# A change to a kernel

A Trainium2 kernel in raw Bass. Each change is traced through the code before it is run; then its result is given, and at the end why.

## The inputs

From the reference program:

~~~python
kernel_name = 'mk_metaformer_d2_conv_nchw96_r2_c54151'
~~~

The reference program's inputs, by name, type and shape:

~~~text
x: float32 [16, 48, 64, 64]
L0_conv_dw_w: float32 [4, 48, 1, 3, 3]
L0_conv_dw_b: float32 [4, 48]
L0_conv_pw_w: float32 [4, 48, 48, 1, 1]
L0_conv_pw_b: float32 [4, 48]
L0_conv_router_w: float32 [4, 48]
L0_conv_router_b: float32 [4]
L0_ffn_W1: float32 [192, 48]
L0_ffn_b1: float32 [192]
L0_ffn_W2: float32 [48, 192]
L0_ffn_b2: float32 [48]
L1_conv_ln_w: float32 [48]
L1_conv_ln_b: float32 [48]
L1_conv_in_w: float32 [4, 192, 48]
L1_conv_conv_w: float32 [4, 96, 4]
L1_conv_conv_b: float32 [4, 96]
L1_conv_xp_w: float32 [4, 38, 96]
L1_conv_dt_w: float32 [4, 96, 6]
L1_conv_dt_b: float32 [4, 96]
L1_conv_A_log: float32 [4, 96, 16]
L1_conv_Dp: float32 [4, 96]
L1_conv_out_w: float32 [4, 48, 96]
L1_ffn_W1: float32 [192, 48]
L1_ffn_b1: float32 [192]
L1_ffn_W2: float32 [48, 192]
L1_ffn_b2: float32 [48]
~~~

## The kernel

This version passes the check below. Parts that the changes do not touch are left out, as marked.

~~~python
from contextlib import ExitStack
import numpy as np
import concourse.bass as bass
from concourse import mybir
F32 = mybir.dt.float32
F16 = mybir.dt.float16
BF16 = mybir.dt.bfloat16
F8 = mybir.dt.float8e5
ALU = mybir.AluOpType
ACT = mybir.ActivationFunctionType
AXX = mybir.AxisListType.X
B, C, H, W = 16, 48, 64, 64
R = 2 * C
PX = H * W
PAIRS = B // 2
CH = 512
NCH = PX // CH
ROWS = CH // W
E = 4
TAPS = 9
HP = H + 2
HID = 4 * C
GRP = 32
GB = 4
NG = GRP // GB
ST = GRP * 2
QH = H // 2
L = QH * QH
DI = 2 * C
NS = 16
KC = 4
PADL = KC - 1
DG = 128 // NS
G = DI // DG
BLK = 32
NB = DI // BLK
GPB = BLK // DG
QUADS = 4
UNITS = 2 * QUADS
TRIO = 3
DBC = 3
COPIES = 2
DAS = 3
PRS = 4
XSW = L + 2
PE_XI, PE_Z, PE_DT = 0, 2, 3
ACT_SILU, ACT_DT, ACT_SOFT, ACT_P0, ACT_P1 = 1, 3, 4, 7, 8
DVE_DELTA = 5
POOL_U, POOL_R, POOL_P2 = 5, 6, 7
SP_SHIFT, SP_BC, SP_B, SP_DL, SP_C = 5, 6, 7, 8, 10
SP_P0, SP_P1, SP_P2 = 10, 11, 11
S_GATE, S_SKIP, S_OUT = 1, 4, 8
ACT_TAPS, DVE_TAPS, PE_TAPS = (0, 1, 2), (3, 4, 5), (6, 7, 8)
LN_DEPTH = 4
ARENA = 31400
WS = KC + 3
SM = TAPS + 2
def program(nc, a):
    ctx = ExitStack()
    def sb(name, shape, dt=F32):
        return ctx.enter_context(nc.sbuf_tensor(name, shape, dt))
    def sem(name):
        return ctx.enter_context(nc.semaphore(name))
    with ctx:
        ident = sb("ident", [128, 128])
        centre = sb("centre", [R, R])
        average = sb("average", [R, R])
        pool_mask = sb("pool_mask", [R, R])
        dct_t = sb("dct_t", [128, 128])
        dct_i = sb("dct_i", [128, 128])
        sel_centre = sb("sel_centre", [128, 128])
        spread = sb("spread", [R, GPB, 128], BF16)
        gather = sb("gather", [128, GPB, BLK])
        tab_small = sb("tab_small", [R, E, SM])
        tab_pw = sb("tab_pw", [R, E, R])
        router_w = sb("router_w", [R, E])
        router_b = sb("router_b", [R, E])
        rank = sb("rank", [R, E])
        eps = sb("eps", [128, 3])
        w1 = sb("w1", [R, 2, 3, 128], F8)
        w2 = sb("w2", [128, 2, 3, R], F8)
        b1q = sb("b1q", [128, 2, 2], F8)
        b2q = sb("b2q", [R, 2], F8)
        b1 = sb("b1", [128, 2, 2])
# ... lines 85 to 111 left out
        top = [0]
        def cut(rows, n, dt=F32, at=None):
            if at is None:
                at = top[0]
                top[0] += n
            v = arena[0:rows, at:at + n]
            return v if dt == F32 else v.bitcast(dt)
# ... lines 119 to 128 left out
        xq8 = cut(R, 2 * CH // 4, F8).rearrange("p (b n) -> p b n", b=2)
        hf = cut(128, 2 * 3 * CH // 2, F16).rearrange("p (b n) -> p b n", b=2)
        hr = cut(128, 2 * 3 * CH // 2, F16).rearrange("p (b n) -> p b n", b=2)
        h8 = cut(128, 2 * 3 * CH // 4, F8).rearrange("p (b n) -> p b n", b=2)
        yf = cut(R, 2 * CH // 2, F16).rearrange("p (b n) -> p b n", b=2)
        yb = cut(R, 2 * CH // 2, F16).rearrange("p (b n) -> p b n", b=2)
        assert top[0] <= ARENA
        top[0] = 0
        w1f = cut(R, 2 * 3 * 128).rearrange("p (l b m) -> p l b m", l=2, b=3)
        w2f = cut(128, 2 * 3 * R).rearrange("p (l b m) -> p l b m", l=2, b=3)
        b1f = cut(128, 4).rearrange("p (l b) -> p l b", l=2)
        b2f = cut(R, 2)
        spread_in = cut(R, GPB * 128).rearrange("p (r m) -> p r m", r=GPB)
        xp_dt = cut(6, QUADS * DI).rearrange("p (q d) -> p q d", q=QUADS)
        dt_w = cut(6, QUADS * DI).rearrange("p (q d) -> p q d", q=QUADS)
        a_log = cut(128, QUADS * G).rearrange("p (q g) -> p q g", q=QUADS)
        a_exp = cut(128, QUADS * G).rearrange("p (q g) -> p q g", q=QUADS)
        wi_raw = cut(R, QUADS * 3 * DI).rearrange("p (q j d) -> p q j d", q=QUADS, j=3)
        cw = cut(R, QUADS * 3 * DI).rearrange("p (q j d) -> p q j d", q=QUADS, j=3)
        top[0] = 0
        two_of = lambda t: t.rearrange("p (i n) -> p i n", i=2)
        xs = cut(R, 2 * XSW).rearrange("p (i n) -> p i n", i=2)
        xi = two_of(cut(DI, 2 * L))
        sz = two_of(cut(DI, 2 * L))
        yz = two_of(cut(DI, 2 * L))
        sp = cut(R, 2 * NB * L // 2, BF16).rearrange("p (i b n) -> p i b n", i=2, b=NB)
        bmat = two_of(cut(128, 2 * L))
        cmat = two_of(cut(128, 2 * L))
        at_delta = top[0]
        delta = cut(DI, L)
        bc_rows = arena[DI:128, at_delta:at_delta + L]
        soft = cut(DI, L)
        u = soft
        parts = [cut(DI, L // 2, BF16) for _ in range(3)]
        dbc = cut(128, DBC * L).rearrange("p (b n) -> p b n", b=DBC)
        da = cut(128, DAS * L).rearrange("p (b n) -> p b n", b=DAS)
        hs = two_of(cut(128, 2 * L))
        pr = cut(128, PRS * L).rearrange("p (b n) -> p b n", b=PRS)
        assert top[0] <= ARENA, top[0]
        ps = ctx.enter_context(nc.psum_tensor("ps", [128, 8, 512], F32))
        def two(b, rows=128):
            return ps[0:rows, b:b + 2, :].rearrange("p b n -> p (b n)")
        const_in = sem("const_in")
        setup_dve = sem("setup_dve")
        setup_pe = sem("setup_pe")
        setup_act = sem("setup_act")
# ... lines 175 to 212 left out
        xi_ps = sem("xi_ps")
        z_ps = sem("z_ps")
        xi_ready = sem("xi_ready")
        sz_ready = sem("sz_ready")
        dt_ready = sem("dt_ready")
        bc_evac = sem("bc_evac")
        bc_out = sem("bc_out")
        b_in = sem("b_in")
        c_in = sem("c_in")
        soft_act = sem("soft_act")
        delta_ready = sem("delta_ready")
        delta_out = sem("delta_out")
        dbc_in = [sem("dbc_in0"), sem("dbc_in1"), sem("dbc_in2")]
        u_ready = sem("u_ready")
        part0 = sem("part0")
        rest1 = sem("rest1")
        part1 = sem("part1")
        part2 = sem("part2")
        sp_in = [sem("sp_in0"), sem("sp_in1")]
        taps_step = sem("taps_step")
        prods_ready = sem("prods_ready")
        first_taps = sem("first_taps")
        conv_done = sem("conv_done")
        mo_copied = sem("mo_copied")
        ubc_ready = sem("ubc_ready")
        da_ready = sem("da_ready")
        bu_ready = sem("bu_ready")
        h_ready = sem("h_ready")
        pr_ready = sem("pr_ready")
        y_acc = sem("y_acc")
        yz_ready = sem("yz_ready")
        mo_ready = sem("mo_ready")
        loads = [
            (ident[:], "ident"), (centre[:], "centre"), (average[:], "average"),
            (pool_mask[:], "pool_mask"), (dct_t[:], "dct_t"), (dct_i[:], "dct_i"),
            (sel_centre[:], "sel_centre"), (spread_in, "spread"), (gather[:], "gather"),
            (tab_small[:], "tab_small"), (tab_pw[:], "tab_pw"), (router_w[:], "router_w"),
            (router_b[:], "router_b"), (rank[:], "rank"), (eps[:], "eps"), (w1f, "w1"),
            (w2f, "w2"), (b1f, "b1"), (b2f, "b2"), (ln_wb[:], "ln_wb"), (xp_dt, "xp_dt"),
            (dt_w, "dt_w"), (a_log, "a_log"), (small_all[:], "small"),
            (wdt_all[:, :, DI:], "xp_bc"), (wi_raw, "wi_raw"), (cw, "conv_bc"), (wo[:], "wo"),
        ]
        CONST_IN = 16 * len(loads)
        ONE = 1
        T_IN, C_COL, T_ROW, C_ROW, T_NORM, T_OUT, C_INVH, T_BACK, C_INVW = range(9)
        NCR = GRP * R // 512
        SIZE = {s: NG for s in range(9)}
        SIZE[C_ROW] = NCR
        BY_ACT = [T_IN, C_COL, T_ROW, C_ROW, T_NORM, C_INVH, T_BACK]
        PS_PAIR = sum(SIZE.values())
        ACT_PAIR = sum(SIZE[s] for s in BY_ACT)
        def ps_before(s):
            return sum(SIZE[t] for t in range(s))
        def act_before(s):
            return sum(SIZE[t] for t in BY_ACT if t < s)
        IN_ORDER = (NG // 2,) + tuple(c for c in range(NG) if c != NG // 2)
        centre_ps = ps[:, NG // 2, GB * R:(GB + 1) * R]
        (D_SUMS, D_MASKED, _, D_CENTRED2, _, D_VAR2, D_NORMED2, _) = range(1, 9)
        A_SQUARE = 1
        (A_LOG_V, A_LOG_S, A_RSTD, A_ROOT, A_SQUARE2, _, A_LOG2, A_RSTD2) = range(NG + 1, NG + 9)
        LN_DVE, LN_ACT = 8, NG + 8
        CHAIN = 38
        SPL = 16 * 3 * NB
        XSL = 16 * 2
        def flat(t):
            return t.rearrange("p g r -> p (g r)")
        def image(t):
            return t.rearrange("p (h w) -> p h w", w=W)
        def tap_source(t, k):
            dy, dx = divmod(k, 3)
            return padded[:, t * ROWS + dy:t * ROWS + dy + ROWS, dx:dx + W]
        def scan_stage(prep, first, step, last):
            for slot in range(G):
                prep(slot, 0)
            first()
            for v in range(UNITS):
                for m in range(G):
                    step(v, m)
                    if v + 1 < UNITS:
                        prep(m, v + 1)
            last()
        def after(v, m, k):
            n = v * G + m + k
            return divmod(n, G)
        def settled(eng):
            eng.nop(nofuse=True)
        block = ctx.enter_context(nc.Block())
        @block.sync
        def _(sync):
# ... lines 302 to 307 left out
            def pair(p, last):
                def shifted(v):
                    q, i = divmod(v, 2)
                    if v >= 2:
                        sync.wait_ge(z_ps, 2 * (p * UNITS + v - 1))
                    for h in range(2):
                        sync.dma_start(xs[h * C:(h + 1) * C, i, PADL - h:XSW],
                                       xq[i * C:(i + 1) * C, q * L:q * L + XSW - PADL + h]).then_inc(xs_in[i], 16)
                def spread_delta(v, m):
                    n = p * UNITS * G + v * G + m
                    b, r = m % TRIO, m // TRIO
                    g = b * GPB + r
                    if m == 0:
                        sync.wait_ge(delta_out, (p * UNITS + v + 1) * 16 * COPIES)
                        settled(sync)
                    if v or m >= DBC:
                        sync.wait_ge(da_ready, n - DBC + 1)
                    sync.dma_start(dbc[:, m % DBC, :],
                                   a["dl"][v % 2][g * DG:(g + 1) * DG].rearrange("d c (o n) -> (d c) o n", o=1)
                                   .broadcast_to([DG * COPIES, NS // COPIES, L])).then_inc(dbc_in[m % DBC], 16)
                def prep(slot, v):
                    V = p * UNITS + v
                    q, i = divmod(v, 2)
                    if slot == SP_SHIFT and v + 1 < UNITS and v >= 1:
                        shifted(v + 1)
                    if slot == SP_BC:
                        sync.wait_ge(bc_evac, V + 1)
                        sync.dma_start(a["bc"][i], bc_rows).then_inc(bc_out, 16)
                    if slot == SP_B:
                        sync.wait_ge(bc_out, (V + 1) * 16)
                        settled(sync)
                        if v >= 2:
                            sync.wait_ge(bu_ready, (V - 1) * G)
                        sync.dma_start(bmat[:, i, :], a["bc"][i][0:NS, :].rearrange("(o s) n -> o s n", o=1)
                                       .broadcast_to([DG, NS, L])).then_inc(b_in, 16)
                    if slot == SP_DL:
                        sync.wait_ge(delta_ready, V + 1)
                        for c in range(COPIES):
                            sync.dma_start(a["dl"][i][:, c, :], delta).then_inc(delta_out, 16)
                    if slot == SP_C:
                        if v >= 2:
                            sync.wait_ge(pr_ready, (V - 1) * G)
                        sync.dma_start(cmat[:, i, :], a["bc"][i][NS:2 * NS, :].rearrange("(o s) n -> o s n", o=1)
                                       .broadcast_to([DG, NS, L])).then_inc(c_in, 16)
                    for k, at, done in ((0, SP_P0, part0), (1, SP_P1, part1), (2, SP_P2, part2)):
                        if slot == at:
                            sync.wait_ge(done, V + 1)
                            for b in range(NB):
                                sync.dma_start(sp[k * BLK:(k + 1) * BLK, i, b, :],
                                               parts[k][b * BLK:(b + 1) * BLK, :]).then_inc(sp_in[i], 16)
                def first():
                    for m in range(DBC):
                        spread_delta(0, m)
                def step(v, m):
                    w, k = after(v, m, DBC)
                    if w < UNITS:
                        spread_delta(w, k)
                sync.wait_ge(xs_zero, p + 1)
                sync.wait_ge(pix_act, p * ACT_PAIR + act_before(C_INVH))
                shifted(0)
                shifted(1)
                scan_stage(prep, first, step, lambda: None)
# ... lines 370 to 381 left out
        def _(pe):
            pe.wait_ge(const_in, CONST_IN)
            for q in range(QUADS):
                mm = pe.matmul(ps[0:DI, q, 0:DI], xp_dt[:, q, :], dt_w[:, q, :], start=True, stop=True)
            mm.then_inc(setup_pe, 1)
            pe.wait_ge(setup_dve, 1)
            def norm_mean(n, j, src, depth, first):
                if not (first and j < depth):
                    pe.wait_ge(normed, n - depth + 1)
                pe.matmul(ps[0:R, j % depth, :], centre[:], src[:, j * CH:(j + 1) * CH],
                          start=True, stop=True).then_inc(centred, 1)
            def norm_var(n, j, depth, first):
                pe.wait_ge(squared, n + 1)
                if not (first and j < depth):
                    pe.wait_ge(logged, n - depth + 1)
                pe.matmul(ps[0:R, depth + j % depth, :], average[:], sq[:, j % depth, :],
                          start=True, stop=True).then_inc(averaged, 1)
            def ffn(p, layer, chunk_ready):
                n0 = p * 3 * NCH + (1 + layer) * NCH
                f0 = p * 2 * NCH + layer * NCH
                for t in range(NCH + 3):
# ... lines 403 to 407 left out
                    if 0 <= t - 2 < NCH:
# ... lines 409 to 415 left out
                        for b in range(3):
                            mm = pe.matmul(ps[:, 4 + b, :], w1[:, layer, b, :], xq8[:, j % 2, :],
                                           start=True, stop=True)
                        mm.then_inc(fc1_ready, 1)
                    if 0 <= t - 3 < NCH:
                        j = t - 3
# ... lines 422 to 425 left out
                        for b in range(3):
                            mm = pe.matmul(ps[0:R, 7, :], w2[:, layer, b, :],
                                           h8[:, j % 2, b * CH:(b + 1) * CH],
                                           start=(b == 0), stop=(b == 2))
                        mm.then_inc(fc2_ready, 1)
            def turn(src, rows_in, rows_out, ready):
                for c in range(NG):
                    ready(c)
                    for g in range(GB):
                        mm = pe.transpose(ps[0:rows_out, c, g * rows_in:(g + 1) * rows_in],
                                          src(c * GB + g), ident[0:rows_in, 0:rows_in])
                    mm.then_inc(pix_ps, 1)
            def transform(src, mat, ready):
                for c in range(NG):
                    ready(c)
                    for g in range(GB):
                        mm = pe.matmul(ps[0:R, c, g * 128:(g + 1) * 128], src(c * GB + g), mat[:],
                                       start=True, stop=True)
                    mm.then_inc(pix_ps, 1)
            with pe.Fori(0, PAIRS) as p:
                pe.wait_ge(x_in, (p + 1) * 16)
# ... lines 447 to 455 left out
                pe.matmul(ps[0:R, 4, 0:E], pool_lhs[:], router_w[:], start=True,
                          stop=True).then_inc(logits_ready, 1)
                pe.wait_ge(expert_ready, p + 1)
                for t in range(NCH + 2):
                    if t < NCH:
                        if t >= 4:
                            pe.wait_ge(conv_done, p * NCH + t - 3)
                        for k in PE_TAPS:
                            mm = pe.matmul(ps[0:R, t % 4, :], diag[:, k, :], tap_source(t, k),
                                           start=(k == PE_TAPS[0]), stop=(k == PE_TAPS[-1]))
                        mm.then_inc(conv_ready, 1)
                    if t >= 2:
                        j = t - 2
# ... lines 469 to 471 left out
                        pe.matmul(ps[0:R, 4 + j % 4, :], pw_gated[:], gel[:, j % 2, :],
                                  start=True, stop=True).then_inc(pw_ready, 1)
                pe.wait_ge(conv_done, (p + 1) * NCH)
                ffn(p, 0, lambda t: pe.wait_ge(mixed, p * NCH + t + 1))
                pe.wait_ge(normed, p * 3 * NCH + 2 * NCH)
                pe.wait_ge(hf_ready, p * 2 * NCH + NCH)
                for n, c in enumerate(IN_ORDER):
                    pe.wait_ge(ffn_done, p * 2 * NCH + c + 1 + ONE)
                    for g in range(GB):
                        px = (c * GB + g) * 128
                        mm = pe.matmul(ps[:, c, g * R:(g + 1) * R], x[:, px:px + 128], centre[:],
                                       start=True, stop=True)
                    mm.then_inc(pix_ps, 1)
                    if n == 1:
                        pe.wait_ge(ln_act, p * LN_ACT + A_SQUARE)
                        pe.matmul(centre_ps, sel_centre[:], pix[:, GRP // 2, :], start=True,
                                  stop=True).then_inc(cen_ps, 1)
                def by_half(step):
                    def ready(c):
                        if c % (NG // 2) == 0:
                            pe.wait_ge(ln_dve, p * LN_DVE + step + c // (NG // 2))
                    return ready
                def all_by_act(stage):
                    def ready(c):
                        if c == 0:
                            pe.wait_ge(pix_act, p * ACT_PAIR + act_before(stage))
                    return ready
                transform(lambda g: pix[:, g, :], dct_t, by_half(D_MASKED))
                turn(lambda g: col[:, g * 128:(g + 1) * 128], R, 128, all_by_act(T_ROW))
                for c in range(NCR):
                    turned = -(-(c + 1) * 512 // (GB * R))
                    pe.wait_ge(pix_act, p * ACT_PAIR + act_before(T_ROW) + turned)
                    pe.matmul(ps[:, c, :], dct_t[:], flat(pix2)[:, c * 512:(c + 1) * 512], start=True,
                              stop=True).then_inc(pix_ps, 1)
                turn(lambda g: pix[:, g, :], 128, R, by_half(D_NORMED2))
                pe.wait_ge(pix_act, p * ACT_PAIR + act_before(C_INVH))
                settled(pe)
                def prep(slot, v):
                    V = p * UNITS + v
                    q, i = divmod(v, 2)
                    if slot == PE_XI:
                        pe.wait_ge(xs_in[i], (p * QUADS + q + 1) * XSL)
                        if v >= 1:
                            pe.wait_ge(delta_ready, V)
                            pe.wait_ge(bc_evac, V)
                        if v >= 4 and i == 0:
                            pe.wait_ge(mo_copied, p * QUADS + q - 1)
                        for c in range(2):
                            for j in range(2):
                                mm = pe.matmul(ps[0:DI, 6 + c, :], w_in[:, q, j, :],
                                               xs[:, i, c * 512 + 2 * j:c * 512 + 2 * j + 512],
                                               start=(j == 0), stop=(j == 1))
                            mm.then_inc(xi_ps, 1)
                    if slot == PE_Z:
                        for c in range(2):
                            pe.wait_ge(xi_ready, 2 * V + c + 1)
                            pe.matmul(ps[0:DI, 6 + c, :], w_in[:, q, 2, :],
                                      xs[:, i, c * 512 + 2:c * 512 + 2 + 512],
                                      start=True, stop=True).then_inc(z_ps, 1)
                    if slot == PE_DT:
                        pe.wait_ge(sz_ready, 2 * V + 2)
                        for c in range(2):
                            mm = pe.matmul(ps[:, 6 + c, :], wdt_all[:, q, :], xi[:, i, c * 512:(c + 1) * 512],
                                           start=True, stop=True)
                        mm.then_inc(dt_ready, 1)
                def broadcast_u(v, m):
                    n = p * UNITS * G + v * G + m
                    b, r = m % TRIO, m // TRIO
                    i, bank = v % 2, 2 + 2 * (m % 2)
                    if m == 0:
                        pe.wait_ge(sp_in[i], (p * QUADS + v // 2 + 1) * SPL)
                    if v or m >= 2:
                        pe.wait_ge(h_ready, n - 1)
                    for c in range(2):
                        mm = pe.matmul(ps[:, bank + c, :], spread[:, r, :],
                                       sp[:, i, b, c * 512:(c + 1) * 512], start=True, stop=True)
                    mm.then_inc(ubc_ready, 1)
                def skip(v):
                    q, i = divmod(v, 2)
                    if v:
                        pe.wait_ge(yz_ready, p * UNITS + v)
                    for c in range(2):
                        pe.matmul(ps[0:DI, c, :], dskip[:, q, :], xi[:, i, c * 512:(c + 1) * 512],
                                  start=True, stop=False, skip_group_check=True)
                def states(v, r):
                    pe.wait_ge(pr_ready, (p * UNITS + v) * G + TRIO * (r + 1))
                    for c in range(2):
                        for b in range(TRIO):
                            mm = pe.matmul(ps[b * BLK:(b + 1) * BLK, c, :], gather[:, r, :],
                                           pr[:, (r * TRIO + b) % PRS, c * 512:(c + 1) * 512],
                                           start=False, stop=(r == GPB - 1), skip_group_check=True)
                    mm.then_inc(y_acc, 1)
                def project(q):
                    pe.wait_ge(yz_ready, p * UNITS + 2 * q + 2)
                    for c in range(2):
                        for i in range(2):
                            mm = pe.matmul(ps[0:R, 6 + c, :], wo[:, q, i, :], yz[:, i, c * 512:(c + 1) * 512],
                                           start=(i == 0), stop=(i == 1))
                    mm.then_inc(mo_ready, 1)
                def step(v, m):
                    w, k = after(v, m, 1)
                    if w < UNITS:
                        broadcast_u(w, k)
                    if m == S_SKIP:
                        skip(v)
                    if m >= 4 and (m - 4) % TRIO == 0:
                        states(v, (m - 4) // TRIO)
                    if m == 1 and v:
                        states(v - 1, GPB - 1)
                    if m == S_OUT and v >= 2 and v % 2 == 0:
                        pe.wait_ge(delta_ready, p * UNITS + v + 2)
                        pe.wait_ge(bc_evac, p * UNITS + v + 2)
                        project(v // 2 - 1)
                def last():
                    states(UNITS - 1, GPB - 1)
                    project(QUADS - 1)
# ... lines 588 to 597 left out
        def _(act):
# ... lines 599 to 603 left out
            def square(n, j, depth, first):
                act.wait_ge(centred, n + 1)
                if not (first and j < depth):
                    act.wait_ge(averaged, n - depth + 1)
                act.activation(sq[:, j % depth, :], ps[0:R, j % depth, :], ACT.Square).then_inc(squared, 1)
            def inv_std(n, j, e, depth, first):
                act.wait_ge(averaged, n + 1)
                if not (first and j < depth):
                    act.wait_ge(rstd_ready, n - depth + 1)
                act.activation(lnv[:, j % depth, :], ps[0:R, depth + j % depth, :], ACT.Ln,
                               bias=eps[0:R, e:e + 1]).then_inc(logged, 1)
                act.wait_ge(logged, n + 1)
                if not (first and j < depth):
                    act.wait_ge(normed, n - depth + 1)
                act.activation(rstd[:, j % depth, :], lnv[:, j % depth, :], ACT.Exp,
                               scale=-0.5).then_inc(rstd_ready, 1)
            def ffn(p, layer):
                n0 = p * 3 * NCH + (1 + layer) * NCH
                f0 = p * 2 * NCH + layer * NCH
                for t in range(NCH + 2):
# ... lines 624 to 627 left out
                    if 0 <= t - 2 < NCH:
# ... lines 629 to 632 left out
                        act.activation(hf[:, j % 2, :], ps[:, 4:7, :].rearrange("p b n -> p (b n)"),
                                       ACT.Copy).then_inc(hf_ready, 1)
            def evac(p, stage, dst, rows, cols):
                for c in range(SIZE[stage]):
                    act.wait_ge(pix_ps, p * PS_PAIR + ps_before(stage) + c + 1)
                    act.activation(dst[:, c * cols:(c + 1) * cols], ps[0:rows, c, 0:cols],
                                   ACT.Copy).then_inc(pix_act, 1)
            def evac_turned(p, stage, dst):
                turned = dst[:].rearrange("p (v u) -> p u v", u=W)
                for c in range(NG):
                    act.wait_ge(pix_ps, p * PS_PAIR + ps_before(stage) + c + 1)
                    act.activation(turned[:, 2 * GB * c:2 * GB * (c + 1), :],
                                   ps[0:R, c, :].rearrange("p (u v) -> p u v", v=W),
                                   ACT.Copy).then_inc(pix_act, 1)
            with act.Fori(0, PAIRS) as p:
                n0 = p * 3 * NCH
# ... lines 649 to 674 left out
                for n, c in enumerate(IN_ORDER):
                    act.wait_ge(pix_ps, p * PS_PAIR + ps_before(T_IN) + n + 1)
                    act.activation(chunk(pix, c), ps[:, c, 0:GB * R], ACT.Copy).then_inc(pix_act, 1)
                    act.activation(chunk(pix2, c), ps[:, c, 0:GB * R], ACT.Square).then_inc(ln_act, 1)
                l0 = p * LN_ACT
# ... lines 680 to 707 left out
                def prep(slot, v):
                    V = p * UNITS + v
                    q, i = divmod(v, 2)
                    if slot == ACT_SILU:
                        act.preload_act_table(ACT.Silu)
                        if v >= 2:
                            act.wait_ge(y_acc, (V - 2) * GPB + 1)
                        for c in range(2):
                            act.wait_ge(xi_ps, 2 * V + c + 1)
                            act.activation(xi[:, i, c * 512:(c + 1) * 512], ps[0:DI, 6 + c, :], ACT.Silu,
                                           bias=small_all[:, q, KC:KC + 1]).then_inc(xi_ready, 1)
                        if v >= 2:
                            act.wait_ge(yz_ready, V - 1)
                        for c in range(2):
                            act.wait_ge(z_ps, 2 * V + c + 1)
                            act.activation(sz[:, i, c * 512:(c + 1) * 512], ps[0:DI, 6 + c, :],
                                           ACT.Silu).then_inc(sz_ready, 1)
                        exp_table()
                    if slot == ACT_DT:
                        bias = small_all[:, q, KC + 1:KC + 2]
                        act.wait_ge(dt_ready, V + 1)
                        if v:
                            act.wait_ge(bc_out, V * 16)
                        act.activation(bc_rows, two(6)[DI:128, :], ACT.Copy).then_inc(bc_evac, 1)
                        if v:
                            act.wait_ge(part2, V)
                        act.activation(soft, two(6, DI), ACT.Abs, bias=bias).then_inc(soft_act, 1)
                        act.activation(two(6, DI), two(6, DI), ACT.Relu, bias=bias).then_inc(soft_act, 1)
                    if slot == ACT_SOFT:
                        act.wait_ge(soft_act, V * 4 + 1)
                        act.activation(soft, soft, ACT.Exp, scale=-1.0).then_inc(soft_act, 1)
                        act.wait_ge(soft_act, V * 4 + 3)
                        act.activation(soft, soft, ACT.Ln, bias=eps[0:DI, 2:3]).then_inc(soft_act, 1)
                    if slot == ACT_P0:
                        act.wait_ge(u_ready, V + 1)
                        if v:
                            act.wait_ge(sp_in[1 - i], (p * QUADS + (v - 1) // 2 + 1) * SPL)
                        act.activation(parts[0], u, ACT.Copy).then_inc(part0, 1)
                    if slot == ACT_P1:
                        act.wait_ge(rest1, V + 1)
                        act.activation(parts[1], u, ACT.Copy).then_inc(part1, 1)
                def decay(v, m):
                    n = p * UNITS * G + v * G + m
                    act.wait_ge(dbc_in[m % DBC], 16 * (p * UNITS * G // DBC + (v * G + m) // DBC + 1))
                    if v or m >= DAS:
                        act.wait_ge(h_ready, n - DAS + 1)
                    act.activation(da[:, m % DAS, :], dbc[:, m % DBC, :], ACT.Exp,
                                   scale=a_all[:, v // 2, m:m + 1]).then_inc(da_ready, 1)
                def first():
                    for m in range(DAS - 1):
                        decay(0, m)
                def copy_out(q):
                    act.wait_ge(mo_ready, p * QUADS + q + 1)
                    colq = col[:].rearrange("p (b w a h) -> p a b h w", a=2, b=2, w=QH)
                    act.activation(colq[:, q // 2, q % 2], two(6, R).rearrange("p (h w) -> p h w", w=QH),
                                   ACT.Copy).then_inc(mo_copied, 1)
                def step(v, m):
                    w, k = after(v, m, DAS - 1)
                    if w < UNITS:
                        decay(w, k)
                    if m == S_OUT + 1 and v >= 2 and v % 2 == 0:
                        copy_out(v // 2 - 1)
                scan_stage(prep, first, step, lambda: copy_out(QUADS - 1))
                evac_turned(p, C_INVH, xq)
                evac(p, T_BACK, flat(pix), 128, GB * R)
                ffn(p, 1)
        @block.vector
        def _(dve):
            dve.wait_ge(const_in, CONST_IN)
            for f, r in ((w1f, w1[:]), (w2f, w2[:]), (b1f, b1q[:]), (b2f, b2q[:])):
                last = dve.tensor_copy(r, f, saturate=False)
            last.then_inc(dve_chain, 1)
            dve.wait_ge(dve_chain, 1)
            dve.tensor_copy(spread[:], spread_in)
            dve.tensor_copy(b1[:], b1q[:])
            dve.tensor_copy(b2[:], b2q[:])
            dve.wait_ge(setup_act, 1)
            dve.tensor_scalar(a_all[:], a_exp, -1.0, None, ALU.mult)
            dve.tensor_tensor(w_in[:], wi_raw, cw, ALU.mult)
            for q in range(QUADS):
                dve.tensor_scalar(dskip[:, q, :], ident[0:DI, 0:DI], small_all[:, q, KC + 2:KC + 3], None,
                                  ALU.mult)
            dve.wait_ge(setup_pe, 1)
            dve.tensor_copy(wdt_all[:, :, 0:DI], ps[0:DI, 0:QUADS, 0:DI]).then_inc(setup_dve, 1)
            dve.wait_ge(setup_dve, 1)
            def ffn(p, layer):
# ... lines 794 to 833 left out
            with dve.Fori(0, PAIRS) as p:
                steps = [0]
                def link(ins):
                    steps[0] += 1
                    ins.then_inc(dve_chain, 1)
                    dve.wait_ge(dve_chain, p * CHAIN + 1 + steps[0])
# ... lines 840 to 915 left out
                def subtract_mean(src, h):
                    link(dve.reduce_sum(half_st(0, h), rows(half(src, h)), AXX))
                    link(dve.tensor_scalar(half_st(1, h), half_st(0, h), 1.0 / C, None, ALU.mult))
                    dve.tensor_tensor(rows(half(pix, h)), rows(half(src, h)), spread_c(half_st(1, h)),
                                      ALU.subtract).then_inc(ln_dve, 1)
                def scale(k, h):
                    dve.tensor_tensor(rows(half(pix, h)), rows(half(pix, h)), spread_c(half_st(k, h)),
                                      ALU.mult).then_inc(ln_dve, 1)
# ... lines 924 to 966 left out
                def prep(slot, v):
                    V = p * UNITS + v
                    if slot == DVE_DELTA:
                        dve.wait_ge(soft_act, V * 4 + 4)
                        if v:
                            dve.wait_ge(delta_out, V * 16 * COPIES)
                            dve.wait_ge(u_ready, V)
                        dve.tensor_tensor(delta, two(6, DI), soft, ALU.add).then_inc(delta_ready, 1)
                def gate(v):
                    V = p * UNITS + v
                    dve.wait_ge(y_acc, (V + 1) * GPB)
                    if v >= 2:
                        dve.wait_ge(mo_ready, p * QUADS + v // 2)
                    dve.tensor_tensor(yz[:, v % 2, :], two(0, DI), sz[:, v % 2, :], ALU.mult).then_inc(yz_ready, 1)
                def step(v, m):
                    V = p * UNITS + v
                    n = V * G + m
                    if m == 0:
                        dve.wait_ge(b_in, (V + 1) * 16)
                    driven = two(2 + 2 * (m % 2))
                    dve.wait_ge(ubc_ready, n + 1)
                    dve.tensor_tensor(driven, driven, bmat[:, v % 2, :], ALU.mult).then_inc(bu_ready, 1)
                    dve.wait_ge(da_ready, n + 1)
                    if v or m >= 2:
                        dve.wait_ge(pr_ready, n - 1)
                    dve.wait_ge(bu_ready, n + 1)
                    dve.tensor_tensor_scan(hs[:, m % 2, :], da[:, m % DAS, :], driven, 0.0,
                                           ALU.mult, ALU.add).then_inc(h_ready, 1)
                    if m == S_GATE and v:
                        gate(v - 1)
# ... lines 997 to 1007 left out
        def _(pool):
            pool.wait_ge(setup_dve, 1)
            def ffn(p, layer):
                f0 = p * 2 * NCH + layer * NCH
                for j in range(NCH):
                    pool.wait_ge(yb_ready, f0 + j + 1)
                    xj = x[:, j * CH:(j + 1) * CH]
                    pool.tensor_tensor(xj, xj, yb[:, j % 2, :], ALU.add).then_inc(ffn_done, 1)
            with pool.Fori(0, PAIRS) as p:
# ... lines 1017 to 1032 left out
                for n, c in enumerate(IN_ORDER):
                    if c >= NG // 2:
                        groups = slice(c * GB, (c + 1) * GB)
                        pool.wait_ge(pix_act, p * ACT_PAIR + act_before(T_IN) + n + 1)
                        pool.tensor_tensor(xd[:, groups, :], pix[:, groups, :],
                                           cb[:].rearrange("p (o r) -> p o r", o=1)
                                           .broadcast_to([128, GB, R]), ALU.mult).then_inc(half_products, 1)
                pool.wait_ge(pix_act, p * ACT_PAIR + act_before(C_INVH))
                settled(pool)
                pool.memset(xs[:, :, 0:PADL], 0.0).then_inc(xs_zero, 1)
                def prep(slot, v):
                    V = p * UNITS + v
                    i = v % 2
                    if slot == POOL_U:
                        pool.wait_ge(delta_ready, V + 1)
                        pool.tensor_tensor(u, delta, xi[:, i, :], ALU.mult).then_inc(u_ready, 1)
                    if slot == POOL_R:
                        pool.wait_ge(part0, V + 1)
                        pool.tensor_tensor(u, u, parts[0], ALU.subtract).then_inc(rest1, 1)
                    if slot == POOL_P2:
                        pool.wait_ge(part1, V + 1)
                        pool.tensor_tensor(parts[2], u, parts[1], ALU.subtract).then_inc(part2, 1)
                def step(v, m):
                    V = p * UNITS + v
                    n = V * G + m
                    if m == 0:
                        pool.wait_ge(c_in, (V + 1) * 16)
                    pool.wait_ge(h_ready, n + 1)
                    if v or m >= PRS:
                        pool.wait_ge(y_acc, V * GPB + (m - PRS) // TRIO + 1)
                    pool.tensor_tensor(pr[:, m % PRS, :], hs[:, m % 2, :], cmat[:, v % 2, :],
                                       ALU.mult).then_inc(pr_ready, 1)
                scan_stage(prep, lambda: None, step, lambda: None)
                ffn(p, 1)
def dct_matrix(n):
    k = np.arange(n)
    m = np.cos(np.pi * (2 * k[None, :] + 1) * k[:, None] / (2 * n)) * np.sqrt(2.0 / n)
    m[0] *= 1.0 / np.sqrt(2.0)
    return m.astype(np.float32)
def constants():
    row = np.arange(R)
    same = (row[:, None] // C == row[None, :] // C).astype(np.float32)
    m = dct_matrix(H)
    two_of = lambda t: np.kron(np.eye(2, dtype=np.float32), t)
    state_row = np.arange(128) // NS
    spread = np.zeros((R, GPB, 128), np.float32)
    for r in range(GPB):
        for k in range(3):
            spread[k * BLK + DG * r + state_row, r, np.arange(128)] = 1.0
    gather = np.zeros((128, GPB, BLK), np.float32)
    for r in range(GPB):
        gather[np.arange(128), r, DG * r + state_row] = 1.0
    sel = np.zeros((128, 128), np.float32)
    sel[W // 2] = 1.0
    return {
        "ident": np.eye(128, dtype=np.float32),
        "centre": np.eye(R, dtype=np.float32) - same / np.float32(C),
        "average": same / np.float32(C),
        "pool_mask": same / np.float32(PX),
        "dct_t": two_of(m.T), "dct_i": two_of(m),
        "sel_centre": sel,
        "spread": spread,
        "gather": gather,
        "rank": np.tile(np.arange(E, 0, -1, dtype=np.float32), (R, 1)),
        "eps": np.tile(np.array([1e-6, 1e-5, 1.0], np.float32), (128, 1)),
    }
def layouts(v):
    f = {k: np.asarray(t) for k, t in v.items()}
    def twice(t):
        return np.concatenate([t, t], axis=0)
    def diagonal(t):
        o = np.zeros((2, t.shape[0], 2, t.shape[1]), np.float32)
        o[0, :, 0] = t
        o[1, :, 1] = t
        return o.reshape(2 * t.shape[0], 2 * t.shape[1])
# ... lines 1108 to 1114 left out
    o["router_b"] = np.tile(f["L0_conv_router_b"], (R, 1))
# ... lines 1116 to 1156 left out
def kernel(**inputs):
# ... lines 1158 to 1161 left out
    args = {k: nc.dram_tensor(f"in_{k}", t.shape, mybir.dt.from_np(t.dtype), kind="ExternalInput").ap()
            for k, t in arrays.items()}
    args["bc"] = nc.dram_tensor("bc", (2, 2 * NS, PX // QUADS), F32, kind="Internal").ap()
    args["dl"] = nc.dram_tensor("dl", (2, DI, COPIES, L), F32, kind="Internal").ap()
    args["out"] = nc.dram_tensor("out", (PAIRS, R, PX), F32, kind="ExternalOutput").ap()
# ... lines 1167 to 1170 left out
~~~

## The check

Each version is built for the chip and then run in the instruction-level simulator with its race detector on. The run must end, and the outputs must be finite and agree with the reference within bounds. A version can fail by a data race, a semaphore race, a deadlock, NaN or inf, wrong values, a read of memory that it has not written, or a refusal by the build. The simulator fills memory that was never written with NaN and refuses most reads of bytes that still belong to an earlier tile. The race detector takes semaphore waits and drains, with what follows from them, as order. Queue order serves between TensorE's matmuls and transposes, except in the row-tile case below; on another engine it does not order a compute instruction's write after an earlier compute instruction's read, whatever the distance. It also counts as data races, when nothing orders them, two engines on one PSUM bank and 32-partition quadrant, reads included; two matmuls from different row tiles of one tiling mode into one bank and quadrant; and two Pool instructions in which different Q7 cores both read or both write the same 16 partitions, the cores being counted from each operand's start partition. A wait on an engine's compute instruction covers its earlier compute instructions. Most reads of SBUF or PSUM bytes last written under another tensor's name are refused, padding included.

## Change 1, to the kernel above

~~~diff
--- before.py
+++ after.py
@@ -4,7 +4,6 @@
 from concourse import mybir
 F32 = mybir.dt.float32
 F16 = mybir.dt.float16
-BF16 = mybir.dt.bfloat16
 F8 = mybir.dt.float8e5
 ALU = mybir.AluOpType
 ACT = mybir.ActivationFunctionType
@@ -33,26 +32,26 @@
 DG = 128 // NS
 G = DI // DG
 BLK = 32
-NB = DI // BLK
+ROWG = 128 // BLK
 GPB = BLK // DG
 QUADS = 4
 UNITS = 2 * QUADS
 TRIO = 3
-DBC = 3
+DBC = 4
 COPIES = 2
 DAS = 3
 PRS = 4
 XSW = L + 2
 PE_XI, PE_Z, PE_DT = 0, 2, 3
-ACT_SILU, ACT_DT, ACT_SOFT, ACT_P0, ACT_P1 = 1, 3, 4, 7, 8
+ACT_SILU, ACT_DT, ACT_SOFT = 1, 3, 4
 DVE_DELTA = 5
-POOL_U, POOL_R, POOL_P2 = 5, 6, 7
-SP_SHIFT, SP_BC, SP_B, SP_DL, SP_C = 5, 6, 7, 8, 10
-SP_P0, SP_P1, SP_P2 = 10, 11, 11
+POOL_U = 5
+SP_SHIFT, SP_BC, SP_DL, SP_B, SP_C = 5, 6, 7, 8, 10
+SP_U = 10
 S_GATE, S_SKIP, S_OUT = 1, 4, 8
 ACT_TAPS, DVE_TAPS, PE_TAPS = (0, 1, 2), (3, 4, 5), (6, 7, 8)
 LN_DEPTH = 4
-ARENA = 31400
+ARENA = 31200
 WS = KC + 3
 SM = TAPS + 2
 def program(nc, a):
@@ -69,7 +68,7 @@
         dct_t = sb("dct_t", [128, 128])
         dct_i = sb("dct_i", [128, 128])
         sel_centre = sb("sel_centre", [128, 128])
-        spread = sb("spread", [R, GPB, 128], BF16)
+        spread = sb("spread", [128, GPB, 128])
         gather = sb("gather", [128, GPB, BLK])
         tab_small = sb("tab_small", [R, E, SM])
         tab_pw = sb("tab_pw", [R, E, R])
@@ -138,7 +137,6 @@
         w2f = cut(128, 2 * 3 * R).rearrange("p (l b m) -> p l b m", l=2, b=3)
         b1f = cut(128, 4).rearrange("p (l b) -> p l b", l=2)
         b2f = cut(R, 2)
-        spread_in = cut(R, GPB * 128).rearrange("p (r m) -> p r m", r=GPB)
         xp_dt = cut(6, QUADS * DI).rearrange("p (q d) -> p q d", q=QUADS)
         dt_w = cut(6, QUADS * DI).rearrange("p (q d) -> p q d", q=QUADS)
         a_log = cut(128, QUADS * G).rearrange("p (q g) -> p q g", q=QUADS)
@@ -151,15 +149,14 @@
         xi = two_of(cut(DI, 2 * L))
         sz = two_of(cut(DI, 2 * L))
         yz = two_of(cut(DI, 2 * L))
-        sp = cut(R, 2 * NB * L // 2, BF16).rearrange("p (i b n) -> p i b n", i=2, b=NB)
         bmat = two_of(cut(128, 2 * L))
         cmat = two_of(cut(128, 2 * L))
         at_delta = top[0]
         delta = cut(DI, L)
         bc_rows = arena[DI:128, at_delta:at_delta + L]
         soft = cut(DI, L)
-        u = soft
-        parts = [cut(DI, L // 2, BF16) for _ in range(3)]
+        u = two_of(cut(DI, 2 * L))
+        u_low = cut(128, 2 * 512).rearrange("p (i n) -> p i n", i=2)
         dbc = cut(128, DBC * L).rearrange("p (b n) -> p b n", b=DBC)
         da = cut(128, DAS * L).rearrange("p (b n) -> p b n", b=DAS)
         hs = two_of(cut(128, 2 * L))
@@ -222,13 +219,9 @@
         soft_act = sem("soft_act")
         delta_ready = sem("delta_ready")
         delta_out = sem("delta_out")
-        dbc_in = [sem("dbc_in0"), sem("dbc_in1"), sem("dbc_in2")]
+        dbc_in = [sem("dbc_in0"), sem("dbc_in1"), sem("dbc_in2"), sem("dbc_in3")]
         u_ready = sem("u_ready")
-        part0 = sem("part0")
-        rest1 = sem("rest1")
-        part1 = sem("part1")
-        part2 = sem("part2")
-        sp_in = [sem("sp_in0"), sem("sp_in1")]
+        u_low_in = [sem("u_low_in0"), sem("u_low_in1")]
         taps_step = sem("taps_step")
         prods_ready = sem("prods_ready")
         first_taps = sem("first_taps")
@@ -245,7 +238,7 @@
         loads = [
             (ident[:], "ident"), (centre[:], "centre"), (average[:], "average"),
             (pool_mask[:], "pool_mask"), (dct_t[:], "dct_t"), (dct_i[:], "dct_i"),
-            (sel_centre[:], "sel_centre"), (spread_in, "spread"), (gather[:], "gather"),
+            (sel_centre[:], "sel_centre"), (spread[:], "spread"), (gather[:], "gather"),
             (tab_small[:], "tab_small"), (tab_pw[:], "tab_pw"), (router_w[:], "router_w"),
             (router_b[:], "router_b"), (rank[:], "rank"), (eps[:], "eps"), (w1f, "w1"),
             (w2f, "w2"), (b1f, "b1"), (b2f, "b2"), (ln_wb[:], "ln_wb"), (xp_dt, "xp_dt"),
@@ -272,7 +265,6 @@
         (A_LOG_V, A_LOG_S, A_RSTD, A_ROOT, A_SQUARE2, _, A_LOG2, A_RSTD2) = range(NG + 1, NG + 9)
         LN_DVE, LN_ACT = 8, NG + 8
         CHAIN = 38
-        SPL = 16 * 3 * NB
         XSL = 16 * 2
         def flat(t):
             return t.rearrange("p g r -> p (g r)")
@@ -349,12 +341,9 @@
                             sync.wait_ge(pr_ready, (V - 1) * G)
                         sync.dma_start(cmat[:, i, :], a["bc"][i][NS:2 * NS, :].rearrange("(o s) n -> o s n", o=1)
                                        .broadcast_to([DG, NS, L])).then_inc(c_in, 16)
-                    for k, at, done in ((0, SP_P0, part0), (1, SP_P1, part1), (2, SP_P2, part2)):
-                        if slot == at:
-                            sync.wait_ge(done, V + 1)
-                            for b in range(NB):
-                                sync.dma_start(sp[k * BLK:(k + 1) * BLK, i, b, :],
-                                               parts[k][b * BLK:(b + 1) * BLK, :]).then_inc(sp_in[i], 16)
+                    if slot == SP_U:
+                        sync.wait_ge(u_ready, V + 1)
+                        sync.dma_start(u_low[BLK:128, i, :], u[:, i, 512:1024]).then_inc(u_low_in[i], 16)
                 def first():
                     for m in range(DBC):
                         spread_delta(0, m)
@@ -539,12 +528,14 @@
                     b, r = m % TRIO, m // TRIO
                     i, bank = v % 2, 2 + 2 * (m % 2)
                     if m == 0:
-                        pe.wait_ge(sp_in[i], (p * QUADS + v // 2 + 1) * SPL)
+                        pe.wait_ge(u_ready, p * UNITS + v + 1)
+                        pe.wait_ge(u_low_in[i], (p * QUADS + v // 2 + 1) * 16)
                     if v or m >= 2:
                         pe.wait_ge(h_ready, n - 1)
-                    for c in range(2):
-                        mm = pe.matmul(ps[:, bank + c, :], spread[:, r, :],
-                                       sp[:, i, b, c * 512:(c + 1) * 512], start=True, stop=True)
+                    rows = [slice((b + c) * BLK, (b + c + 1) * BLK) for c in range(2)]
+                    pe.matmul(ps[:, bank, :], spread[rows[0], r, :], u[rows[0], i, 0:512], start=True, stop=True)
+                    mm = pe.matmul(ps[:, bank + 1, :], spread[rows[1], r, :], u_low[rows[1], i, :],
+                                   start=True, stop=True)
                     mm.then_inc(ubc_ready, 1)
                 def skip(v):
                     q, i = divmod(v, 2)
@@ -730,7 +721,7 @@
                             act.wait_ge(bc_out, V * 16)
                         act.activation(bc_rows, two(6)[DI:128, :], ACT.Copy).then_inc(bc_evac, 1)
                         if v:
-                            act.wait_ge(part2, V)
+                            act.wait_ge(delta_ready, V)
                         act.activation(soft, two(6, DI), ACT.Abs, bias=bias).then_inc(soft_act, 1)
                         act.activation(two(6, DI), two(6, DI), ACT.Relu, bias=bias).then_inc(soft_act, 1)
                     if slot == ACT_SOFT:
@@ -738,14 +729,6 @@
                         act.activation(soft, soft, ACT.Exp, scale=-1.0).then_inc(soft_act, 1)
                         act.wait_ge(soft_act, V * 4 + 3)
                         act.activation(soft, soft, ACT.Ln, bias=eps[0:DI, 2:3]).then_inc(soft_act, 1)
-                    if slot == ACT_P0:
-                        act.wait_ge(u_ready, V + 1)
-                        if v:
-                            act.wait_ge(sp_in[1 - i], (p * QUADS + (v - 1) // 2 + 1) * SPL)
-                        act.activation(parts[0], u, ACT.Copy).then_inc(part0, 1)
-                    if slot == ACT_P1:
-                        act.wait_ge(rest1, V + 1)
-                        act.activation(parts[1], u, ACT.Copy).then_inc(part1, 1)
                 def decay(v, m):
                     n = p * UNITS * G + v * G + m
                     act.wait_ge(dbc_in[m % DBC], 16 * (p * UNITS * G // DBC + (v * G + m) // DBC + 1))
@@ -778,7 +761,6 @@
                 last = dve.tensor_copy(r, f, saturate=False)
             last.then_inc(dve_chain, 1)
             dve.wait_ge(dve_chain, 1)
-            dve.tensor_copy(spread[:], spread_in)
             dve.tensor_copy(b1[:], b1q[:])
             dve.tensor_copy(b2[:], b2q[:])
             dve.wait_ge(setup_act, 1)
@@ -1045,13 +1027,9 @@
                     i = v % 2
                     if slot == POOL_U:
                         pool.wait_ge(delta_ready, V + 1)
-                        pool.tensor_tensor(u, delta, xi[:, i, :], ALU.mult).then_inc(u_ready, 1)
-                    if slot == POOL_R:
-                        pool.wait_ge(part0, V + 1)
-                        pool.tensor_tensor(u, u, parts[0], ALU.subtract).then_inc(rest1, 1)
-                    if slot == POOL_P2:
-                        pool.wait_ge(part1, V + 1)
-                        pool.tensor_tensor(parts[2], u, parts[1], ALU.subtract).then_inc(part2, 1)
+                        if v >= 2:
+                            pool.wait_ge(ubc_ready, (V - 1) * G)
+                        pool.tensor_tensor(u[:, i, :], delta, xi[:, i, :], ALU.mult).then_inc(u_ready, 1)
                 def step(v, m):
                     V = p * UNITS + v
                     n = V * G + m
@@ -1075,9 +1053,9 @@
     m = dct_matrix(H)
     two_of = lambda t: np.kron(np.eye(2, dtype=np.float32), t)
     state_row = np.arange(128) // NS
-    spread = np.zeros((R, GPB, 128), np.float32)
+    spread = np.zeros((128, GPB, 128), np.float32)
     for r in range(GPB):
-        for k in range(3):
+        for k in range(ROWG):
             spread[k * BLK + DG * r + state_row, r, np.arange(128)] = 1.0
     gather = np.zeros((128, GPB, BLK), np.float32)
     for r in range(GPB):
~~~

### Trace

1. Hunks in order.
- `BF16` and `NB` go, and `ROWG` = 4 comes in.
- `DBC` goes from 3 to 4.
- The slots of P0, P1, R, P2 go. `SP_DL` is now 7 (was 8), `SP_B` is 8 (was 7), `SP_U` is 10.
- `ARENA` is 31200. `spread` becomes fp32 `[128, 4, 128]`, loaded directly, and `spread_in` is cut.
- `sp` and `parts` go. `u` becomes its own two-slot buffer, and `u_low` `[128, 2, 512]` is new.
- Semaphores: a fourth `dbc_in`; `u_low_in[2]` replaces `part*`, `rest1` and `sp_in`.
- SP copies the upper half of `u` to `u_low` rows 32:128.
- `broadcast_u` becomes two K=32 fp32 matmuls.
- ACT waits `delta_ready, V` before `soft`, and its P0/P1 slots vanish. DVE drops the spread copy. Pool writes `u[:, i, :]` behind a `ubc_ready` wait. `constants` fills four blocks of `spread`.

2. Space. Scan cuts in words: xs 2052, then xi, sz, yz 2048 each gives 8196. bmat and cmat give 12292; delta and soft 14340; u 16388; u_low 17412; dbc 4096 gives 21508; da 3072 gives 24580; hs 26628; pr 4096 gives 30724. That is within 31200. Part of the first phase's cuts (lines 119 to 128) is left out, so its sum against 31200 cannot be formed. Across SBUF, `spread` adds 1024 B per partition and the arena drops 800 B, a net 224 B.

3. Does the arithmetic of `broadcast_u` hold? For m=0, b=0, r=0: `rows` are 0:32 and 32:64. The first matmul uses `spread[0:32]` with `u[0:32, i, 0:512]`. The second uses `spread[32:64]` with `u_low[32:64]`, and the DMA `u_low[BLK:128, i, :], u[:, i, 512:1024]` put u rows 0:32 there. For m=5, b=2, r=1: rows 64:96 and 96:128; u_low 96:128 holds u rows 64:96. `spread[k*BLK + 8r + state_row, r, ·]` selects u row 32b+8r+state, which equals g*8+state with `g = b * GPB + r`. m=11 (b=2, r=3) selects rows 88:96. `spread` is filled for k=0..3, so block 96:128 is non-zero. u_low rows 0:32 are never written and never read, since b+1 ≥ 1.

4. Operand legality. Both operands of each matmul start at the same partition, one of 0, 32, 64, 96; the Trainium skill (TensorE: Matmul & The Clock Gate) lists these as row tile positions. The output is 512 fp32 columns, one bank each. Both operands are fp32, as in `gather` times `pr`. Dropping the exact three-way bf16 split leaves fp32 times 1.0, so no loss beyond that of the other fp32 matmuls is expected.

5. Row tiles in one bank? The PSUM page of the Trainium skill says different row tiles must not access one bank together. The pair at one m uses row tiles b and b+1, but banks `bank` and `bank + 1`: 2 and 3, or 4 and 5. The next use of bank 2 is m+2, from another row tile. m=2 waits `h_ready` ≥ n-1 = 1; scan 0 ran after DVE's `ubc_ready` ≥ 1, which is raised by the second matmul and covers the first. At (1,0), n=12, the wait is h_ready ≥ 11, so scan 10 on bank 2 is done. At v=0, m=0 and 1 have no such wait; PE's own `pix_act` wait for C_INVH covers the evacuated earlier stages. No overlap remains, and DVE's accesses are likewise ordered.

6. Reuse of `u[i]`. Pool at v≥2 waits `ubc_ready, (V - 1) * G`: for V=2, 12, so all twelve broadcasts of unit 0 have completed. Those followed PE's wait on `u_low_in[0]` ≥ 16, so the DMA's read of `u[:,0]` is also over. For V=7, ubc_ready ≥ 72 means units 0..5 are done. For p≥1 and v<2 Pool's `pix_act` wait at the new pair lies behind the whole previous scan.

7. Reuse of `u_low[i]`. SP's only printed wait is `u_ready, V + 1`. Is the earlier matmul's read ordered? Pool issued that u write after the `ubc_ready` wait of step 6, so it follows through. PE's count: per parity four DMAs per pair, `(p*QUADS + v//2 + 1)*16`; v=0 gives 16, v=7 gives 64 on slot 1. One DMA per semaphore is in flight, so no mixed increments can meet the wait.

8. `dbc` with four slots. 12 and 96 both divide by 4. Slot m%4 gets 24 DMAs a pair; `p*96//4 + (v*12+m)//4 + 1` gives 1 at (0,0), 2 at (0,4), 4 at (1,0), 24 at (7,11). Reissue waits `da_ready` ≥ n-3, meaning decay n-4, the slot's last reader, is done.

9. Does the longer lead deadlock SP? In `step(v,8)` `after` gives (v+1,0), which waits `delta_out` for unit v+1. Those DMAs are issued in `prep(7, v+1)`, one step earlier, because `SP_DL` is now 7. With 8 they would come after the wait. In turn `SP_DL` waits delta_ready from DVE's slot 5 after scan (v,5); that needs ACT slot 4, which needs decay (v,6) and scan (v,3). SP has already loaded dbc through (v,11) by then. This is acyclic.

10. `SP_U` at slot 10 in step (v,10) follows spread_delta(v+1,2), needing decay (v,10), issued at ACT step (v,8) behind scan (v,7). PE broadcasts (v,7) at its step 6. PE first needs u_low at step (v,11). Pool's u at slot 5 needs only unit v-1's broadcasts. For v=0, SP goes 6, 7, 8, 10, each served by the prep slots of ACT, DVE and Pool; PE's `first` is left out (lines 588 to 597). `SP_B` at 8 still precedes DVE's (v+1,0), and `SP_C` at 10 still follows SP's bc_out wait. No cycle appears.

11. Removed waits. `part2` used to guard `soft`, then aliased by `u`. Now soft's last reader is DVE's add, and `delta_ready, V` covers it. ACT's lost `u_ready` wait: could xi[i] be overwritten under Pool's read? Its `y_acc` wait at V-2 covers states that PE issued after its own `u_ready` wait for V-2. `delta` is overwritten behind `u_ready, V` and `delta_out`. DRAM `dl[i]` is rewritten at step (v,7), after SP saw da_ready beyond all of unit v-1, so those reads have landed.

12. First writes. `spread[:]` is in `loads` (still 27 entries) and PE waits `CONST_IN`. u rows 0:96 are written whole by Pool before use, and PE waits `u_ready` itself.

13. Weighing. Nothing found fails. Left-out parts of kernel, layouts, ffn and the first-phase cuts are not judged. The riskiest new access is SP's overwrite of `u_low[i]` with no direct wait on PE, closed by `pool.wait_ge(ubc_ready, (V - 1) * G)` before `u_ready`. The forecast is that the version will pass, with a build refusal over the smaller arena or a leftover name as the residual risk.

Verdict before the run: it passes the check (chance of passing: 87 in 100).

### Result

The version passed the check. It also gave the right result on a Trainium2 chip.

## Why change 1 passed

A near version deadlocked:

~~~text
DeadlockException: Deadlock detected!
simulate(): machine quiescent with 6 timeline(s) still parked — deadlock:
  Core 0: SP waits for an instruction of its own.
  The program has branches, so an instruction said to be still to come may never run.
  Core 0: SP is stuck at I-176 (EventSemaphore, just before kernel.py:317): delta_out (Sem154) is 32 and must be >= 64. SP I-112 (DMACopy, kernel.py:338) adds 16 on each pass of its loop, and SP is stuck in that loop at I-176; 31 more instructions would add to it.
[cut]
~~~

From that version to this one:

~~~diff
--- before.py
+++ after.py
@@ -47,5 +47,5 @@
 DVE_DELTA = 5
 POOL_U = 5
-SP_SHIFT, SP_BC, SP_B, SP_DL, SP_C = 5, 6, 7, 8, 10
+SP_SHIFT, SP_BC, SP_DL, SP_B, SP_C = 5, 6, 7, 8, 10
 SP_U = 10
 S_GATE, S_SKIP, S_OUT = 1, 4, 8
~~~

The easiest place to break was SP's own instruction order. With `DBC = 4`, `after(v, m, DBC)` reaches (v+1, 0) at step (v, 8), where `spread_delta` waits `delta_out` for `(p * UNITS + v + 1) * 16 * COPIES`. For unit 1 of the first pair that is 64, since each unit adds two increments of 16.

`scan_stage` calls `step(v, m)` before `prep(m, v + 1)`. In this version `SP_DL` is 7, so unit 1's two DMAs into `a["dl"]` are issued in `prep(7, 1)`, ahead of `step(0, 8)`. With the near version's `SP_DL` of 8 they would come right after that wait, on the same queue.

Its message shows this: SP is stuck at I-176 with `delta_out` 32, needing 64, while the message names SP's I-112, with 31 more instructions, as adding to it, and says "SP waits for an instruction of its own". The only lines that differ swap `SP_DL` and `SP_B`. With `DBC = 3` before the change, the wait stood at step (v, 9), so slot 8 was early enough.

The deciding rule comes from the code's order and the message: an engine parked on a wait cannot issue its own later increment. `SP_B` at 8 still follows `SP_BC` at 6. The chip run, a separate result, was also right.

The trace in hindsight. The forecast was right. Step 9 decided it: it placed the wait at step (v, 8), the DMAs at `prep(7, v+1)`, and foresaw that slot 8 would put them after the wait.

Step 12 is false in "still 27 entries": `loads` lists 28. Step 10 is false in "needs only unit v-1's broadcasts": Pool's slot also has `pool.wait_ge(delta_ready, V + 1)`. Neither changes the outcome.

The result settles the doubts over the smaller arena, leftover names and the first-phase cuts in left-out lines. Step 10 left PE's `first` unseen, and step 2 could not form the first-phase sum.

To carry over. When a prefetch depth such as `DBC` grows, recompute at which step the queue first waits for the next unit's data, and check that the same queue issues the producing DMAs before that step.
